# A change to a kernel

A Trainium2 kernel in raw Bass. Each change is traced through the code before it is run; then its result is given, and at the end why.

## The inputs

The reference program's inputs, by name, type and shape:

~~~text
x: float32 [2, 1024, 256]
ctx_768: float32 [2, 77, 192]
L0_attn_Wq: float32 [256, 256]
L0_attn_Wk: float32 [256, 256]
L0_attn_Wv: float32 [256, 256]
L0_attn_Wo: float32 [256, 256]
L0_attn_last_k_init: float32 [63, 16, 16]
L0_attn_last_v_init: float32 [63, 16, 16]
L0_xattn_w_q: float32 [256, 1024]
L0_xattn_w_k: float32 [192, 1024]
L0_xattn_w_v: float32 [192, 1024]
L0_xattn_w_out: float32 [1024, 256]
L0_xattn_b_out: float32 [256]
L0_ffn_shared_w1: float32 [256, 1024]
L0_ffn_shared_b1: float32 [1024]
L0_ffn_shared_w2: float32 [1024, 256]
L0_ffn_shared_b2: float32 [256]
L0_ffn_router_w: float32 [256, 8]
L0_ffn_router_b: float32 [8]
L0_ffn_exp_w1: float32 [8, 256, 1024]
L0_ffn_exp_b1: float32 [8, 1024]
L0_ffn_exp_w2: float32 [8, 1024, 256]
L0_ffn_exp_b2: float32 [8, 256]
~~~

## The kernel

This version passes the check below. Parts that the changes do not touch are left out, as marked.

~~~python
import numpy as np
import concourse.bass as bass
from concourse import mybir
from concourse.alu_op_type import AluOpType as ALU
ACT = mybir.ActivationFunctionType
AX = mybir.AxisListType
F32 = mybir.dt.float32
F32R = mybir.dt.float32r
BF16 = mybir.dt.bfloat16
I32 = mybir.dt.int32
U32 = mybir.dt.uint32
P = 128
# ... lines 13 to 15 left out
class Region:
    def __init__(self, nc, start, end):
        self.nc, self.at, self.end = nc, start, end
    def place(self, name, shape, dtype):
        size = int(np.prod(shape[1:])) * (2 if dtype == BF16 else 4)
        t = self.nc.alloc_sbuf_tensor_at(name, shape, dtype, offset=self.at)
# ... lines 22 to 28 stand in the diff
        if k < len(beside):
            beside[k]()
    with eng.Fori(lag // 2, pairs) as j:
        body(base + j * 2, 0, [True] * stages)
# ... lines 33 to 38 stand in the diff
    TOK = B * L
    NT = TOK // P
    TB = L // P
    W1, H, DH = last_k.shape
    W = W1 + 1
    DC = D // P
    CK, CD = ctx.shape[1:]
    XA = xq.shape[1]
    XH = 16
    XD = XA // XH
# ... lines 49 to 52 left out
    E, _, FF = ew1.shape
    KF = FF // P
# ... lines 55 to 62 left out
    of = out.rearrange("b l d -> (b l) d").rearrange("(t p) d -> p t d", p=P)
    base = (nc.sbuf_base + 63) // 64 * 64
    top = nc.sbuf_usable_end
    keep = Region(nc, base, base + 24 * 1024)
    X = keep.place("X", [P, NT, D], F32)
    ident = keep.place("ident", [P, P], F32)
    identb = keep.place("identb", [P, P], BF16)
    ones = keep.place("ones", [P, P], BF16)
    before = keep.place("before", [P, P], BF16)
# ... lines 72 to 75 left out
    shared_b1 = keep.place("shared_b1", [P, KF], F32)
    rb_all = keep.place("rb_all", [P, E], F32)
    r1 = keep.at
# ... lines 79 to 84 left out
    GT = 2
    GN = GT * P
    GROUPS = NT // GT
    FRONT = 4
    reg = Region(nc, r1, r3)
# ... lines 90 to 93 left out
    reg = Region(nc, r2, r3)
# ... lines 95 to 98 left out
    reg = Region(nc, r3, top)
# ... lines 100 to 108 left out
    r3b = reg.at
# ... lines 110 to 113 left out
    idle = Region(nc, r1 + 4 * WN, r2)
# ... lines 115 to 125 left out
    reg = Region(nc, r1, r2)
# ... lines 127 to 133 left out
    reg = Region(nc, r3b, top)
    VZ = P + 2 * CK + P
    VB = reg.place("VB", [P, HP, B, VZ], F32)
    reg = Region(nc, r2, r3)
# ... lines 138 to 141 left out
    reg = Region(nc, r3, top)
# ... lines 143 to 154 left out
    cum = [reg.place(f"cum{i}", [P, E], BF16) for i in range(2)]
# ... lines 156 to 163 left out
    r3c = reg.at
    XN3c = reg.place("XN3c", [P, D], F32)
    xn2 = reg.place("xn2", [P, D], F32)
    xt2h = reg.place("xt2h", [P, DC, P], F32R)
# ... lines 168 to 173 stand in the diff
    x3t = reg.place("x3t", [P, DC, P], F32)
# ... lines 175 to 184 stand in the diff
    fxl = reg.place("fxl", [P, DC, P], F32R)
    hact = reg.place("hact", [P, FF], F32)
    y_sb = reg.place("y_sb", [P, D], F32)
    e8 = [reg.place(f"e8_{i}", [P, NT, E], F32) for i in range(2)]
    p2 = [reg.place(f"p2_{i}", [P, NT, 2], F32) for i in range(2)]
    s16 = [reg.place(f"s16_{i}", [P, NT], F32) for i in range(3)]
    reg = Region(nc, r1 + 4 * WN + 8 * WN, r3)
    ya = reg.place("ya", [P, NT, D], F32)
    yb = reg.place("yb", [P, NT, D], F32)
# ... lines 194 to 200 stand in the diff
        return sems[name]
    def split_product(pe, o, left, right, start, stop):
        (lh, ll), (rh, rl) = left, right
        pe.matmul(o, lh, rh, start=start, stop=False)
# ... lines 205 to 207 left out
    def pass_waits(eng):
        eng.sem_inc(passed, 1)
    ld = {n: sem("ld_" + n) for n in ("x", "w4", "ctx", "last", "lastv", "xq", "xk", "xv", "xo",
                                      "small", "biases")}
# ... lines 212 to 218 left out
    a_names = ("ln", "xn", "xT", "xh", "xl", "q", "kv", "hq", "lq", "hk", "lk", "v", "v0", "vp", "qT", "qE", "qO",
               "kT", "kA", "kB", "S", "max", "exp", "rq", "nrm", "tr", "ev0", "ev1", "pv", "oh", "ol", "op", "x1")
    a = {n: sem("a_" + n) for n in a_names}
    a_k0 = sem("a_k0")
    c_names = ("ln", "xn", "xT", "xh", "xl", "S", "max", "exp", "rd", "nrm", "pT", "ph", "pl", "o",
               "x2", "ln3", "xn3", "x3c", "x3T", "x3", "lg", "lgc", "wh", "wl", "b2",
               "sel", "rk", "dst")
    c = {n: sem("c_" + n) for n in c_names}
    rt, rt_act, rt_pe, rt_idx, rt_done = (sem(n) for n in ("rt", "rt_act", "rt_pe", "rt_idx", "rt_done"))
# ... lines 228 to 231 left out
    f_names = ("xT", "xh", "xl", "up", "add", "act", "hT", "hh", "hl", "dn", "y")
    f = {n: sem("f_" + n) for n in f_names}
    f_x, f_st = sem("f_x"), sem("f_st")
    h_names = ("xT", "xh", "xl", "up", "act", "hh", "hl", "dn", "y")
# ... lines 236 to 238 left out
    g_add, g_done = sem("g_add"), sem("g_done")
    credited = [*a.values(), *c.values(), *f.values(), f_st]
    C = CREDIT
# ... lines 242 to 250 left out
    def _(sp):
        for n, w in enumerate((wq, wk, wv, wo)):
            sp.dma_start(w4[:, n, :, :], w.rearrange("(c p) i -> p c i", p=P)).then_inc(ld["w4"], 16)
        sp.wait_ge(made_steps, 11)
        sp.dma_start(lastk[1:W, :, :], last_k).then_inc(ld["last"], 16)
        sp.dma_start(ctx_sb[:, :, :], ctx.rearrange("b k d -> k b d")).then_inc(ld["ctx"], 16)
        sp.dma_start(vinit[W + 1:P, :], last_v.rearrange("w h d -> w (h d)")).then_inc(ld["lastv"], 16)
        sp.dma_start(xq_sb[:, :, :], xq.rearrange("(c p) n -> p c n", p=P)).then_inc(ld["xq"], 16)
        for t, w, s in ((xk_sb, xk, "xk"), (xv_sb, xv, "xv")):
            sp.dma_start(t[:, 0, :], w[0:P, :]).then_inc(ld[s], 16)
            sp.dma_start(t[0:CD - P, 1, :], w[P:CD, :]).then_inc(ld[s], 16)
        sp.dma_start(xo_sb[:, :, :], xo.rearrange("(c p) n -> p c n", p=P)).then_inc(ld["xo"], 16)
        sp.dma_start(X[:, :, :], xf).then_inc(ld["x"], 16)
        sp.wait_ge(p_pe, CHUNKS)
        sp.dma_start(raw[:, 0:DC * FF].rearrange("p (c f) -> p c f", c=DC),
                     sw1.rearrange("(c p) f -> p c f", p=P)).then_inc(ld_raw, 16)
        sp.dma_start(raw[:, DC * FF:].rearrange("p (c n) -> p c n", c=KF),
                     sw2.rearrange("(c p) n -> p c n", p=P)).then_inc(ld_raw, 16)
        slot_tiles = slots.rearrange("(t p) d -> t p d", p=P)
        def clear(t, n):
            sp.dma_start(slot_tiles[bass.ds(t, n)].rearrange("t p d -> p t d"),
                         zeros[:, :].unsqueeze(1).broadcast_to([P, n, D])).then_inc(zeroed, 16)
        with sp.Fori(0, NT) as t:
            sp.wait_ge(a["S"], C + t * 4)
            clear(t * E, E)
        clear(NT * E, 2)
        sp.wait_ge(a["x1"], C + NT)
        sp.dma_start(shared_b2[:, :], sb2.rearrange("(o n) -> o n", o=1).broadcast_to([P, D])).then_inc(ld["biases"], 16)
        sp.wait_ge(c["o"], C + NT)
        for e in range(2):
            sp.dma_start(b1_all[:, e, :], eb1[e].rearrange("(o n) -> o n", o=1).broadcast_to([P, FF])).then_inc(ld_b, 16)
            sp.dma_start(b2_all[:, e, :], eb2[e].rearrange("(o n) -> o n", o=1).broadcast_to([P, D])).then_inc(ld_b, 16)
        sp.wait_ge(scattered, 16 * 2 * NT)
        sp.wait_ge(rt_done, 1)
        total = sp.value_load(ends[0:1, E - 1:E], min_val=2 * E, max_val=BLOCKS)
        def place_of(i):
            return sp.value_load(table[0:1, bass.ds(i, 1)], min_val=0, max_val=SLOTS - 1)
        def load_block(i):
            at = place_of(i)
            sp.dma_start(xf_sb[:, :], slot_tiles[bass.ds(at, 1)].rearrange("t p d -> p (t d)")).then_inc(f_x, 16)
        def store_block(i):
            at = place_of(i)
            sp.dma_start(slot_tiles[bass.ds(at, 1)].rearrange("t p d -> p (t d)"), y_sb[:, :]).then_inc(f_st, 16)
        load_block(0)
        sp.wait_ge(f["xT"], C + 1)
        load_block(1)
        sp.wait_ge(f["xT"], C + 2)
        load_block(2)
        with sp.Fori(1, total) as i:
            sp.wait_ge(f["xT"], C + i + 2)
            load_block(i + 2)
            sp.wait_ge(f["y"], C + i)
# ... lines 303 to 308 stand in the diff
            body(k, k, [n <= k for n in range(3)] + [True] * 2)
        for b in range(B):
            with eng.Fori(b * TB // 2 + 1, (b + 1) * TB // 2 - (b + 1) // B) as j:
                body(j * 2, 0, [True] * 5)
                body(j * 2 + 1, 1, [True] * 5)
            if b + 1 < B:
                for k in range(2):
                    body((b + 1) * TB + k, k, [True] * 5, b + 1)
        for k in range(2):
            body(NT - 2 + k, k, [True] * 3 + [k == 0, False])
        for k in range(2):
            body(NT + k, k, [n > k for n in range(3)] + [False] * 2)
# ... lines 321 to 323 left out
    def _(pool):
# ... lines 325 to 327 left out
        def did(ins):
            nonlocal steps
# ... lines 330 to 335 left out
        did(pool.memset(ones[:, :], 1.0))
# ... lines 337 to 345 left out
        for m in (ident, identb):
            did(pool.affine_select(out=m[:, :], in_=m[:, :], compare_op=ALU.not_equal, fill=1.0,
                                   base=0, pattern=[[-1, P]], channel_multiplier=1))
        did(pool.affine_select(out=before[:, :], in_=before[:, :], compare_op=ALU.is_gt, fill=0.0,
                               base=0, pattern=[[1, P]], channel_multiplier=-1))
        for n, base in ((0, 0), (2, -HB)):
            own, prev = window[:, n, :, 0, :], window[:, n, :, 1, :]
            did(pool.affine_select(out=own, in_=own, compare_op=ALU.is_ge, fill=MASKED, base=base,
                                   pattern=[[0, 4], [-1, HB]], channel_multiplier=1))
            did(pool.affine_select(out=prev, in_=prev, compare_op=ALU.is_ge, fill=MASKED, base=-1 - base,
# ... lines 356 to 359 left out
        for half in range(2):
            did(pool.tensor_copy(window[:, 1, :, half, :], window[:, 0, :, 1 - half, :]))
# ... lines 362 to 364 left out
        pool.wait_ge(ld["lastv"], 16)
# ... lines 366 to 440 left out
        def cross(i, par, on):
# ... lines 442 to 445 left out
            if on[1]:
# ... lines 447 to 451 left out
                pool.tensor_tensor(low, raw[:, part], high.bitcast(F32), ALU.subtract).then_inc(c["wl"], 1)
                if t == NT - 1:
                    pool.wait_ge(c["wl"], C + NT)
                    load_half(0, 0)
                    load_half(0, 1)
            if on[5]:
                pool.wait_ge(c["xn3"], C + i - 4)
                xt = X[:, bass.ds(i - 5, 1), :].rearrange("p t d -> p (t d)")
# ... lines 460 to 464 left out
            if on[7]:
                t = i - 7
                pool.wait_ge(c["dst"], C + t + 1)
                pool.wait_ge(c["x3c"], C + t + 1)
# ... lines 469 to 471 left out
        pool.wait_ge(ld["biases"], 32)
        pool.wait_ge(zeroed, 16 * (NT + 1))
        pool.wait_ge(rt_idx, 3)
        for i in range(NT + 7):
            cross(i, i % 2, [0 <= i - n < NT for n in range(8)])
        pool.wait_ge(c["o"], C + NT)
        pool.wait_ge(rt_done, 1)
        for e in range(E):
            place = 1 + e % 2
            if e >= 2:
                gone = pool.value_load(ends[0:1, e - 2:e - 1], min_val=2, max_val=BLOCKS)
                pool.wait_ge(f["up"], gone * 2 + C)
# ... lines 484 to 502 left out
        for t in range(NT):
            for k, y in enumerate((ya, yb)):
                pool.indirect_dma_start(y[:, t, :], None, slots,
                                        bass.IndirectOffsetOnAxis(dest[:, t, k:k + 1], 0)).then_inc(g_y[t], 16)
    self_qkv, self_s, self_t = PQ[0], PQ[1], PQ[2]
    self_o = PQ[3][:, 0, :]
    self_m = PQ[3][:, 1, 0:D]
    BANKS = ((PQ[0][:, 0, :], 0, 6), (PQ[0][:, 1, :], 6, 12), (PQ[1][:, 0, :], 12, XH))
    cross_x = PQ[1][:, 1, 0:D]
    cross_t = (PQ[2][:, 0, :], PQ[2][:, 1, :], PQ[3][:, 0, :])
    TCH = ((0, 4), (4, 8), (8, FC))
    cross_o = PQ[3][:, 1, 0:D]
    cross_l = PQ[3][:, 1, 512 - E:512]
    cross_x3 = PQ[1][:, 1, D:2 * D]
    up = PQ[0]
    down_t = PQ[1]
    down_y = PQ[2][:, 0, 0:D]
    ffn_x = PQ[2][:, 1, 0:D]
# ... lines 521 to 526 stand in the diff
    def _(pe):
        def begins(n):
            if n >= 4:
                pe.wait_ge(p_act, n - 3)
                pe.wait_ge(p_dve, n - 3)
            return PQ[n % 4]
        pe.wait_ge(made_steps, 14)
        pe.wait_ge(ld["w4"], 64)
        for ch in range(DC):
# ... lines 536 to 548 left out
        pe.wait_ge(ld["ctx"], 16)
# ... lines 550 to 561 left out
        pe.wait_ge(ld["xq"], 16)
        for ch in range(2):
# ... lines 564 to 571 left out
        for first, w_sb, s in ((CH_K, xk_sb, "xk"), (CH_V, xv_sb, "xv")):
            pe.wait_ge(ld[s], 32)
            for ch in range(2):
                ps = begins(first + ch)
                for p in range(4):
                    o = ps[:, p // 2, p % 2 * B * CK:(p % 2 + 1) * B * CK]
                    at = (4 * ch + p) * P
                    pe.matmul(o, w_sb[:, 0, at:at + P], cT[:, 0, :], start=True, stop=False)
                    last = pe.matmul(o, w_sb[0:CD - P, 1, at:at + P], cT[0:CD - P, 1, :], start=False, stop=True)
# ... lines 581 to 583 left out
        for n in range(8):
            b, ch, half = n // 4, n // 2 % 2, n % 2
            ps = begins(CH_A + n)
            for p in range(4):
                last = pe.matmul(ps[:, p // 2, p % 2 * 2 * CK:(p % 2 + 1) * 2 * CK],
                                 wqT[:, 4 * half + p, ch * P:(ch + 1) * P], KB[:, b, 4 * half + p, :],
                                 start=True, stop=True)
            last.then_inc(p_pe, 1)
        pe.wait_ge(ld["xo"], 16)
        pe.wait_ge(p_act, CH_V + 2)
        pe.wait_ge(p_dve, CH_V + 2)
        for n, (b, c0) in enumerate(VW_CH):
            ps = begins(CH_VW + n)
            for ch in range(c0, min(c0 + 4, FC)):
# ... lines 598 to 600 left out
                for p in over:
                    at = P + ch * P - 2 * CK * p
# ... lines 603 to 624 left out
        def self_attention(i, par, on, starts=0):
            def scores(s):
# ... lines 627 to 634 left out
                pe.wait_ge(a["exp"], n - 1)
# ... lines 636 to 678 left out
            if on[0]:
                pe.wait_ge(a["xh"], C + i + 1)
                pe.wait_ge(a["xl"], C + i + 1)
# ... lines 682 to 692 left out
            if on[0]:
                pe.wait_ge(a["lq"], C + i + 1)
                if on[3]:
                    pe.wait_ge(a["xl"], C + i + 2)
# ... lines 697 to 722 left out
        def cross(i, par, on):
            if on[2]:
                batch = bass.ds((i - 2) // TB, 1)
                pe.wait_ge(c["xh"], C + i - 1)
                pe.wait_ge(c["xl"], C + i - 1)
                for k, (ps, h0, h1) in enumerate(BANKS):
                    pe.wait_ge(c["exp"], C + (i - 3) * 3 + k + 1)
# ... lines 730 to 734 left out
            if on[1]:
                pe.wait_ge(c["xn"], C + i)
                pe.wait_ge(c["xl"], C + i - 1)
# ... lines 738 to 741 left out
            if on[4]:
                batch = bass.ds((i - 4) // TB, 1)
                pe.wait_ge(c["x2"], C + i - 4)
                pe.wait_ge(c["lgc"], C + i - 5)
                pe.wait_ge(c["dst"], C + i - 6)
                for k, (c0, c1) in enumerate(TCH):
                    pe.wait_ge(c["pl"], C + (i - 4) * 3 + k + 1)
# ... lines 749 to 753 left out
            if on[5]:
                pe.wait_ge(c["xn3"], C + i - 4)
                if on[1]:
                    pe.wait_ge(c["xl"], C + i)
# ... lines 758 to 761 left out
            if on[3]:
                pe.wait_ge(c["nrm"], C + i - 2)
                flat = prob2[1 - par][:, :, :].rearrange("p h k -> p (h k)")
                for k, (c0, c1) in enumerate(TCH):
                    pe.wait_ge(c["pl"], C + (i - 4) * 3 + k + 1)
# ... lines 767 to 770 left out
            if on[5]:
                pe.wait_ge(c["x3"], C + i - 4)
                if on[4]:
                    pe.wait_ge(c["x2"], C + i - 3)
                pe.wait_ge(c["lgc"], C + i - 5)
                pe.wait_ge(c["dst"], C + i - 6)
# ... lines 777 to 779 left out
            if on[6]:
                pe.wait_ge(c["sel"], C + i - 5)
                pe.wait_ge(c["dst"], C + i - 6)
                if on[4]:
# ... lines 784 to 805 stand in the diff
                        left = [wts[:, 0, part, at:at + P] for part in range(2)]
                        o = bank[:, k * GN:(k + 1) * GN]
                        pe.matmul(o, left[0], gxh[:, ch, :], start=ch == 0, stop=False)
# ... lines 809 to 816 stand in the diff
                        pe.wait_ge(h["hl"], 4 * g + k // 2 + 1)
                    rows = slice(m * P, (m + 1) * P)
                    last = split_product(pe, bank, (hth[:, k, rows], htl[:, k, rows]),
# ... lines 820 to 825 stand in the diff
                for ch in range(DC):
                    at = ch * FF + n * 512
                    last = split_product(pe, up[:, n, :], (fxh[:, ch, :], fxl[:, ch, :]),
                                         [wts[:, place, part, at:at + 512] for part in range(2)], ch == 0, ch == 1)
                last.then_inc(f["up"], 1)
# ... lines 831 to 835 left out
        def routed_down(e, i):
            place = 1 + e % 2
            pe.wait_ge(f["hl"], C + i * 2 + 2)
            pe.wait_ge(f["y"], C + i)
            for k in range(KF):
                at = DC * FF + k * D
                last = split_product(pe, down_y, (hth[:, k, 0:P], htl[:, k, 0:P]),
                                     [wts[:, place, part, at:at + D] for part in range(2)], k == 0, k == KF - 1)
            last.then_inc(f["dn"], 1)
        def routed_turns(i):
            for n in range(2):
                pe.wait_ge(f["act"], C + i * 2 + n + 1)
# ... lines 848 to 861 stand in the diff
        routed_transposes(0)
        begin = 0
        for e in range(E):
            end = pe.value_load(ends[0:1, e:e + 1], min_val=2 * (e + 1), max_val=BLOCKS)
            pe.wait_ge(w1_split, e + 1)
            pe.wait_ge(f["xl"], C + begin + 1)
# ... lines 868 to 873 left out
            with pe.Fori(begin + 1, end) as i:
                pe.wait_ge(f["xl"], C + i + 1)
# ... lines 876 to 882 left out
        for g in range(FRONT, GROUPS):
            group_up(g)
            if g + 1 < GROUPS:
                group_transposes(g + 1)
            group_down(g)
    @block.scalar
    def _(act):
        def copy(o, i, scale=1.0):
            return nc.scalar.activation(o, i, ACT.Copy, scale=scale)
        act.dma_start(rw_sb[:, :, :], rw.rearrange("(c p) e -> p c e", p=P)).then_inc(ld["small"], 16)
        act.dma_start(rb_all[:, :], rb.rearrange("(o n) -> o n", o=1).broadcast_to([P, E])).then_inc(ld["small"], 16)
        act.dma_start(b_out[:, :], xb.rearrange("(o n) -> o n", o=1).broadcast_to([P, D])).then_inc(ld["small"], 16)
        act.dma_start(shared_b1[:, :], sb1.rearrange("(k p) -> p k", p=P), allow_slow_non_contiguous=True).then_inc(ld["biases"], 16)
        act.wait_ge(made_steps, 14)
        act.wait_ge(ld["last"], 16)
        copy(ks[0:W, :, 0:16].bitcast(F32R), lastk[:, :, :]).then_inc(ks_hi, 1)
        for ch in range(DC):
            act.wait_ge(p_pe, CH_WT + ch + 1)
            copy(WTh[:, ch, :], PQ[CH_WT + ch][:, :, :].rearrange("p a n -> p (a n)")[:, 0:3 * D]).then_inc(p_act, 1)
        act.wait_ge(p_pe, CH_WO + 1)
        copy(WOh[:, :, :].rearrange("p (a g) n -> p a (g n)", a=2), PQ[CH_WO][:, :, :]).then_inc(p_act, 1)
        act.wait_ge(p_pe, CH_CT + 1)
        copy(cT[:, 0, :], PQ[CH_CT % 4][:, 0, 0:B * CK]).then_inc(p_act, 1)
        act.wait_ge(p_pe, CH_KI + 1)
        copy(kinit[:, 0:4, :], PQ[CH_KI % 4][:, 0, 0:4 * W].rearrange("p (a w) -> p a w", a=4)).then_inc(p_act, 1)
        for ch in range(2):
            act.wait_ge(p_pe, CH_WQ + ch + 1)
            copy(wqT[:, 4 * ch:4 * ch + 2, :], PQ[(CH_WQ + ch) % 4][:, 0, :].rearrange("p (a d) -> p a d", a=2)).then_inc(p_act, 1)
        act.wait_ge(kv_made, 2)
        for first in (CH_K, CH_V):
            for ch in range(2):
                act.wait_ge(p_pe, first + ch + 1)
                for q in range(2):
                    for r in range(2):
                        half = slice(r * XD, (r + 1) * XD)
                        src = PQ[(first + ch) % 4][half, 0, q * B * CK:(q + 1) * B * CK].rearrange("p (b k) -> p b k", b=B)
                        p = 4 * ch + q
                        if first == CH_K:
                            last = copy(KB[half, :, p, r * CK:(r + 1) * CK], src, XD ** -0.5)
                        else:
                            last = copy(VB[half, p, :, P + r * CK:P + (r + 1) * CK], src)
                last.then_inc(p_act, 1)
        for n in range(8):
            b, ch, half = n // 4, n // 2 % 2, n % 2
            act.wait_ge(p_pe, CH_A + n + 1)
            copy(Ah[:, b, ch, half * HALF:(half + 1) * HALF].rearrange("p (a n) -> p a n", a=2),
                 PQ[(CH_A + n) % 4][:, :, 0:HALF // 2]).then_inc(p_act, 1)
        for n, (b, c0) in enumerate(VW_CH):
            act.wait_ge(p_pe, CH_VW + n + 1)
            ps = PQ[(CH_VW + n) % 4]
            if c0 == 0:
                act.wait_ge(vw_biased, b + 1)
            if c0 + 4 <= FC:
                last = copy(VWh[:, b, c0:c0 + 4, :].rearrange("p (a c) d -> p a (c d)", a=2), ps[:, :, :])
# ... lines 937 to 943 left out
        def x_high(t):
            copy(xth[:, :, :], self_qkv[:, 0, D:2 * D].rearrange("p (c n) -> p c n", c=DC)).then_inc(a["xh"], 1)
        def self_attention(i, par, on, starts=0):
            def exponentials(s):
# ... lines 948 to 952 left out
                for j in range(4):
                    u = 4 * s + j
                    last = nc.scalar.activation(prob[s][:, j, :], self_s[:, s % 2, j * P:(j + 1) * P], ACT.Exp,
                                                bias=negm[:, q, u:u + 1], accum_out=den[:, q, u:u + 1])
                last.then_inc(a["exp"], 1)
            def evicted(s):
# ... lines 959 to 964 left out
                copy(pt[1][:, :, :].rearrange("p j n -> p (j n)"), self_t[:, 1, :]).then_inc(a["ev1"], 1)
            def stack_high(o, half, scale, done):
                src = self_qkv[:, half, 0:D].rearrange("p (h d) -> p h d", h=H)
                copy(o.bitcast(F32R), src.unsqueeze(2).broadcast_to([P, H, 2, DH]), scale).then_inc(done, 1)
# ... lines 969 to 979 left out
            if on[2]:
                act.wait_ge(a["pv"], C + (i - 1) * 4)
                act.wait_ge(a["op"], C + i - 2)
                copy(oth[:, :, :, :].rearrange("p c b n -> p b c n"), self_o.rearrange("p (b c n) -> p b c n", b=2, c=4)).then_inc(a["oh"], 1)
            exponentials(1)
            exponentials(2)
            if on[0]:
                act.wait_ge(a["qT"], C + i * 2 + 2)
                copy(Q[par][0:HB, :, :, 0, :].rearrange("p c b n -> p (c b) n"), self_qkv[0:HB, :, :].rearrange("p a (c n) -> p (a c) n", n=HB)).then_inc(a["qE"], 1)
            evicted(1)
            if on[0]:
                act.wait_ge(a["kT"], C + i * 2 + 1)
                act.wait_ge(a["S"], C + (i - 1) * 4 + 2)
                copy(K[:, 0:4, par:par + 3:2, :], self_qkv[:, 0, :].rearrange("p (c e n) -> p c e n", c=4, e=2)).then_inc(a["kA"], 1)
# ... lines 994 to 998 left out
        def cross(i, par, on):
            if on[6]:
                act.wait_ge(c["xn3"], C + i - 5)
                copy(XN3[:, bass.ds(i - 6, 1), :].rearrange("p t d -> p (t d)"), XN3c[:, :]).then_inc(c["x3c"], 1)
# ... lines 1003 to 1005 left out
            for k, (ps, h0, h1) in enumerate(BANKS):
                if on[2]:
                    act.wait_ge(c["max"], C + (i - 2) * 3 + k + 1)
                    for h in range(h0, h1):
                        last = nc.scalar.activation(prob2[par][:, h, :], ps[:, (h - h0) * CK:(h - h0 + 1) * CK], ACT.Exp,
                                                    bias=negm2[:, h:h + 1], accum_out=den2[:, 0, h:h + 1])
                    last.then_inc(c["exp"], 1)
                if on[1] and k == 0:
                    act.wait_ge(c["xT"], C + i)
                    act.wait_ge(c["S"], C + (i - 1) * 3)
                    copy(xt2h[:, :, :], cross_x.rearrange("p (c n) -> p c n", c=DC)).then_inc(c["xh"], 1)
            if on[5]:
                act.wait_ge(c["x3T"], C + i - 4)
                copy(x3t[:, :, :], cross_x3.rearrange("p (c n) -> p c n", c=DC)).then_inc(c["x3"], 1)
            if on[3]:
                act.wait_ge(c["o"], C + i - 3)
                for k, (c0, c1) in enumerate(TCH):
                    act.wait_ge(c["pT"], C + (i - 3) * 3 + k + 1)
                    if k < 2:
                        last = copy(pth[:, c0:c1, :], cross_t[k].rearrange("p (a n) -> p a n", a=4))
                    else:
# ... lines 1027 to 1061 stand in the diff
            nc.scalar.activation(hact[:, n * 512:(n + 1) * 512], up[:, n, :], ACT.Gelu).then_inc(f["act"], 1)
        def routed_x(i):
            act.wait_ge(f["xT"], C + i + 1)
            copy(fxh[:, :, :], ffn_x.rearrange("p (c n) -> p c n", c=DC)).then_inc(f["xh"], 1)
        def routed(i):
# ... lines 1067 to 1069 left out
            for n in range(2):
                act.wait_ge(f["hT"], C + i * 2 + n + 1)
                copy(hth[:, 4 * n:4 * n + 4, 0:P], down_t[:, n, :].rearrange("p (a n) -> p a n", a=4)).then_inc(f["hh"], 1)
# ... lines 1073 to 1075 left out
        with act.Fori(0, total) as i:
            routed(i)
        act.wait_ge(f["dn"], C + total)
        for g in range(FRONT, GROUPS):
# ... lines 1080 to 1088 stand in the diff
            return dve.tensor_tensor(o, whole, high.bitcast(F32), ALU.subtract)
        dve.memset(KB[:, :, :, :], 0.0).then_inc(kv_made, 1)
        dve.memset(VB[:, :, :, :], 0.0).then_inc(kv_made, 1)
        dve.wait_ge(ld["w4"], 64)
# ... lines 1093 to 1099 left out
        less_high(ks[0:W, :, 16:32], lastk[:, :, :], ks[0:W, :, 0:16]).then_inc(ks_lo, 1)
        for ch in range(DC):
            dve.wait_ge(p_act, CH_WT + ch + 1)
            less_high(WTl[:, ch, :], PQ[CH_WT + ch][:, :, :].rearrange("p a n -> p (a n)")[:, 0:3 * D], WTh[:, ch, :]).then_inc(p_dve, 1)
        dve.wait_ge(p_act, CH_WO + 1)
        less_high(WOl[:, :, :].rearrange("p (a g) n -> p a (g n)", a=2), PQ[CH_WO][:, :, :],
                  WOh[:, :, :].rearrange("p (a g) n -> p a (g n)", a=2)).then_inc(p_dve, 1)
        dve.wait_ge(p_pe, CH_CT + 1)
        dve.tensor_copy(cT[0:CD - P, 1, :], PQ[CH_CT % 4][0:CD - P, 1, 0:B * CK]).then_inc(p_dve, 1)
        dve.wait_ge(p_pe, CH_KI + 1)
        dve.tensor_copy(kinit[:, 4:8, :], PQ[CH_KI % 4][:, 1, 0:4 * W].rearrange("p (a w) -> p a w", a=4)).then_inc(p_dve, 1)
        for ch in range(2):
            dve.wait_ge(p_pe, CH_WQ + ch + 1)
            dve.tensor_copy(wqT[:, 4 * ch + 2:4 * ch + 4, :], PQ[(CH_WQ + ch) % 4][:, 1, :].rearrange("p (a d) -> p a d", a=2)).then_inc(p_dve, 1)
        dve.wait_ge(kv_made, 2)
        for first in (CH_K, CH_V):
            for ch in range(2):
                dve.wait_ge(p_pe, first + ch + 1)
                for q in range(2):
                    for r in range(2):
                        half = slice(r * XD, (r + 1) * XD)
                        src = PQ[(first + ch) % 4][half, 1, q * B * CK:(q + 1) * B * CK].rearrange("p (b k) -> p b k", b=B)
                        p = 4 * ch + 2 + q
                        if first == CH_K:
                            last = dve.tensor_scalar(KB[half, :, p, r * CK:(r + 1) * CK], src, XD ** -0.5, None, ALU.mult)
                        else:
                            last = dve.tensor_copy(VB[half, p, :, P + r * CK:P + (r + 1) * CK], src)
                last.then_inc(p_dve, 1)
        for n in range(8):
            b, ch, half = n // 4, n // 2 % 2, n % 2
            cols = slice(half * HALF, (half + 1) * HALF)
            dve.wait_ge(p_act, CH_A + n + 1)
            less_high(Al[:, b, ch, cols].rearrange("p (a n) -> p a n", a=2), PQ[(CH_A + n) % 4][:, :, 0:HALF // 2],
                      Ah[:, b, ch, cols].rearrange("p (a n) -> p a n", a=2)).then_inc(p_dve, 1)
        for n, (b, c0) in enumerate(VW_CH):
            ps = PQ[(CH_VW + n) % 4]
            if c0 == 0:
                dve.wait_ge(ld["small"], 48)
# ... lines 1138 to 1140 left out
            if c0 + 4 <= FC:
                last = less_high(VWl[:, b, c0:c0 + 4, :].rearrange("p (a c) d -> p a (c d)", a=2), ps[:, :, :],
                                 VWh[:, b, c0:c0 + 4, :].rearrange("p (a c) d -> p a (c d)", a=2))
            else:
                less_high(VWl[:, b, c0, :], ps[:, 0, 0:D], VWh[:, b, c0, :])
                last = less_high(VWl[0:FLAST, b, c0 + 1, :], ps[0:FLAST, 0, D:2 * D], VWh[0:FLAST, b, c0 + 1, :])
# ... lines 1147 to 1163 left out
        dve.wait_ge(ld["x"], 16)
# ... lines 1165 to 1175 left out
        def x_low(t):
            dve.wait_ge(a["xh"], C + t + 1)
            less_high(xtl[:, :, :], self_qkv[:, 0, D:2 * D].rearrange("p (c n) -> p c n", c=DC), xth[:, :, :]).then_inc(a["xl"], 1)
        def self_attention(i, par, on, starts=0):
            def peaks(s):
# ... lines 1181 to 1184 left out
                dve.tensor_reduce(negm[:, q, 4 * s:4 * s + 4], self_s[:, s % 2, :].rearrange("p (j n) -> p j n", j=4),
                                  AX.X, ALU.max, negate=True).then_inc(a["max"], 1)
            def inverse_sums(s):
# ... lines 1188 to 1191 left out
                dve.wait_ge(a["exp"], C + t * 4 + s + 1)
# ... lines 1193 to 1208 left out
            if on[0]:
# ... lines 1210 to 1213 left out
                less_high(ks[:, :, 16:32], self_qkv[:, 1, 0:D].rearrange("p (h d) -> p h d", h=H), ks[:, :, 0:16]).then_inc(a["lk"], 1)
# ... lines 1215 to 1221 left out
            if on[2]:
                dve.wait_ge(a["oh"], C + i - 1)
                less_high(otl[:, :, :, :].rearrange("p c b n -> p b c n"), self_o.rearrange("p (b c n) -> p b c n", b=2, c=4),
# ... lines 1225 to 1251 left out
        dve.wait_ge(ld["small"], 48)
        done = 0
        def route(ins):
            nonlocal done
# ... lines 1256 to 1261 stand in the diff
                    return
                dve.wait_ge(c["ph"], C + (i - 4) * 3 + k + 1)
                c0, c1 = TCH[k]
                if k < 2:
                    last = less_high(ptl[:, c0:c1, :], cross_t[k].rearrange("p (a n) -> p a n", a=4), pth[:, c0:c1, :])
                else:
                    less_high(ptl[:, c0, :], cross_t[k][:, 0:P], pth[:, c0, :])
                    last = less_high(ptl[0:FLAST, c0 + 1, :], cross_t[k][0:FLAST, P:2 * P], pth[0:FLAST, c0 + 1, :])
                last.then_inc(c["pl"], 1)
            def peak(k):
# ... lines 1272 to 1274 left out
                dve.wait_ge(c["exp"], C + (i - 3) * 3 + k + 1)
                dve.wait_ge(c["S"], C + (i - 2) * 3 + k + 1)
                dve.tensor_reduce(negm2[:, h0:h1], ps[:, 0:(h1 - h0) * CK].rearrange("p (h k) -> p h k", k=CK),
                                  AX.X, ALU.max, negate=True).then_inc(c["max"], 1)
            if on[7]:
                dve.wait_ge(c["rk"], C + i - 6)
                n_slot = route(dve.tensor_tensor(slot8[:, :], rank_ps, base8[:, :], ALU.add))
# ... lines 1282 to 1286 left out
            if on[7]:
                dve.wait_ge(rt, n_slot)
# ... lines 1289 to 1293 left out
            if on[7]:
                dve.wait_ge(rt, n_prod)
                with nc.allow_low_precision(reason="slot numbers are whole and small"):
                    dve.tensor_reduce(dest[:, i - 7, :], prod[:, :, :], AX.X, ALU.add).then_inc(c["dst"], 1)
            if on[6]:
                dve.wait_ge(rt, n_best)
# ... lines 1300 to 1305 stand in the diff
                                                besti[:, 0:2].unsqueeze(2).broadcast_to([P, 2, E]), ALU.is_equal))
            peak(1)
            if on[6]:
                dve.wait_ge(rt, n_hot)
                dve.tensor_tensor(sel[:, :], hot[:, 0, :], hot[:, 1, :], ALU.add).then_inc(c["sel"], 1)
            peak(2)
            if on[6]:
                dve.wait_ge(c["sel"], C + t + 1)
                counted = route(dve.tensor_tensor(cum[(t + 1) % 2][:, :], cum[t % 2][:, :], sel[:, :], ALU.add))
                assert t < NT - 1 or counted == RT_COUNTED
            if on[1]:
                dve.wait_ge(c["xh"], C + i)
                less_high(xt2l[:, :, :], cross_x.rearrange("p (c n) -> p c n", c=DC), xt2h[:, :, :]).then_inc(c["xl"], 1)
            if on[5]:
                dve.wait_ge(c["x3c"], C + i - 5)
# ... lines 1321 to 1324 left out
            if on[4]:
# ... lines 1326 to 1328 left out
                dve.tensor_tensor(xt, cross_o, xt, ALU.add).then_inc(c["x2"], 1)
                dve.wait_ge(c["x2"], C + t + 1)
                moments3(t)
                variance3(t)
            if on[2]:
                dve.wait_ge(c["exp"], C + (i - 1) * 3)
# ... lines 1335 to 1339 left out
        moments3, variance3, normalized3 = layer_norm_steps(XN3c[:, :], tile_of, stats3, c["ln3"], c["x3T"])
        dve.memset(cum[0][:, :], 0.0)
        for m in sums:
            dve.memset(m[:, 0:E], 0.0)
# ... lines 1344 to 1349 stand in the diff
        def gates_shifted():
            dve.tensor_tensor(shifted, logits[:, :, :], first.broadcast_to([P, NT, E]), ALU.subtract).then_inc(gt, 1)
            dve.tensor_tensor(p2[0][:, :, :], best[:, :, 0:2], first.broadcast_to([P, NT, 2]), ALU.subtract).then_inc(gt, 1)
        def gates():
            gated = GT_SHIFTED
            def step(ins):
                nonlocal gated
# ... lines 1357 to 1360 left out
            step(dve.tensor_reduce(total, expd, AX.X, ALU.add))
# ... lines 1362 to 1367 left out
        def blocks_of_experts():
            def step(ins):
                dve.wait_ge(rt, route(ins))
            dve.wait_ge(rt_pe, 1)
            with nc.allow_low_precision(reason="whole numbers"):
                step(dve.tensor_scalar(countsi[0][:, :], total_ps[0:1, :], float(P - 1), None, ALU.add))
# ... lines 1374 to 1376 left out
            for n, span in enumerate((1, 2, 4)):
                old, new = sums[n % 2], sums[1 - n % 2]
                step(dve.tensor_tensor(new[:, E:], old[:, E:], old[:, E - span:2 * E - span], ALU.add))
            end = sums[1][:, E:]
            over = [1, BLOCKS + 2, E]
            dve.tensor_tensor(ends[:, :], end, sums[1][:, 0:E], ALU.add)
            step(dve.tensor_tensor(later[:, :, :], iotab[:, :].unsqueeze(2).broadcast_to(over), end.unsqueeze(1).broadcast_to(over), ALU.is_ge))
# ... lines 1384 to 1413 stand in the diff
            less_high(fxl[:, :, :], ffn_x.rearrange("p (c n) -> p c n", c=DC), fxh[:, :, :]).then_inc(f["xl"], 1)
        def routed_rows(e, i):
            dve.wait_ge(f["dn"], C + i + 1)
            dve.wait_ge(f_st, i * 16 + C)
            dve.tensor_tensor(y_sb[:, :], down_y, b2_all[:, e % 2, :], ALU.add).then_inc(f["y"], 1)
        def routed(e, i, rows):
            for n in range(2):
                dve.wait_ge(f["up"], C + i * 2 + n + 1)
                dve.tensor_tensor(up[:, n, :], up[:, n, :], b1_all[:, e % 2, n * 512:(n + 1) * 512], ALU.add).then_inc(f["add"], 1)
# ... lines 1423 to 1425 left out
            for n in range(2):
                dve.wait_ge(f["hh"], C + i * 2 + n + 1)
                less_high(htl[:, 4 * n:4 * n + 4, 0:P], down_t[:, n, :].rearrange("p (a n) -> p a n", a=4),
                          hth[:, 4 * n:4 * n + 4, 0:P]).then_inc(f["hl"], 1)
# ... lines 1430 to 1439 left out
            with dve.Fori(begin + 1, end) as i:
                routed(e, i, e)
            begin = end
        routed_rows(E - 1, begin - 1)
        def combine(t):
            dve.wait_ge(g_y[t], 32)
# ... lines 1446 to 1466 stand in the diff
        'L0_xattn_b_out', 'L0_ffn_shared_w1', 'L0_ffn_shared_b1', 'L0_ffn_shared_w2', 'L0_ffn_shared_b2',
        'L0_ffn_router_w', 'L0_ffn_router_b', 'L0_ffn_exp_w1', 'L0_ffn_exp_b1', 'L0_ffn_exp_w2',
        'L0_ffn_exp_b2']
_OUTS = [((2, 1024, 256), 'float32')]
def kernel(**inputs):
# ... lines 1472 to 1481 left out
    for i, (shape, dtype) in enumerate(_OUTS):
# ... lines 1483 to 1487 left out
~~~

## The check

Each version is built for the chip and then run in the instruction-level simulator with its race detector on. The run must end, and the outputs must be finite and agree with the reference within bounds. A version can fail by a data race, a semaphore race, a deadlock, NaN or inf, wrong values, a read of memory that it has not written, or a refusal by the build. The simulator fills memory that was never written with NaN and refuses most reads of bytes that still belong to an earlier tile. The race detector takes semaphore waits and drains, with what follows from them, as order. Queue order serves between TensorE's matmuls and transposes, except in the row-tile case below; on another engine it does not order a compute instruction's write after an earlier compute instruction's read, whatever the distance. It also counts as data races, when nothing orders them, two engines on one PSUM bank and 32-partition quadrant, reads included; two matmuls from different row tiles of one tiling mode into one bank and quadrant; and two Pool instructions in which different Q7 cores both read or both write the same 16 partitions, the cores being counted from each operand's start partition. A wait on an engine's compute instruction covers its earlier compute instructions. Most reads of SBUF or PSUM bytes last written under another tensor's name are refused, padding included.

## Change 1, to the kernel above

~~~diff
--- before.py
+++ after.py
@@ -22,7 +22,7 @@
         self.at += (size + 63) // 64 * 64
         assert self.at <= self.end, (name, self.at, self.end)
         return t
-def sweep(eng, base, pairs, body, stages=3, beside=()):
+def sweep(eng, base, pairs, body, stages=3, beside=(), behind=()):
     lag = stages // 2 * 2
     for k in range(lag):
         body(base + k, k % 2, [n <= k for n in range(stages)])
@@ -33,6 +33,8 @@
         body(base + j * 2 + 1, 1, [True] * stages)
     for k in range(stages - 1):
         body(base + pairs * 2 + k, k % 2, [n > k for n in range(stages)])
+        if k < len(behind):
+            behind[k]()
 def decoder_layer(nc, x, ctx, wq, wk, wv, wo, last_k, last_v, xq, xk, xv, xo, xb,
                   sw1, sb1, sw2, sb2, rw, rb, ew1, eb1, ew2, eb2, out):
     B, L, D = x.shape
@@ -168,6 +170,7 @@
     xt2l = reg.place("xt2l", [P, DC, P], F32R)
     negm2 = reg.place("negm2", [P, XH], F32)
     den2 = reg.place("den2", [P, 2, XH], F32)
+    r3p = reg.at
     prob2 = [reg.place(f"prob2_{i}", [P, XH, CK], F32) for i in range(2)]
     pth = reg.place("pth", [P, FC, P], F32R)
     ptl = reg.place("ptl", [P, FC, P], F32R)
@@ -175,10 +178,11 @@
     stats2 = reg.place("stats2", [P, 16], F32)
     stats3 = reg.place("stats3", [P, 16], F32)
     shared_b2 = reg.place("shared_b2", [P, D], F32)
-    reg = Region(nc, r3c, top)
+    reg = Region(nc, reg.at, top)
     gxh = reg.place("gxh", [P, DC, GN], F32R)
     gxl = reg.place("gxl", [P, DC, GN], F32R)
     hth = reg.place("hth", [P, KF, GN], F32R)
+    reg = Region(nc, r3p, top)
     htl = reg.place("htl", [P, KF, GN], F32R)
     xf_sb = reg.place("xf_sb", [P, D], F32)
     fxh = reg.place("fxh", [P, DC, P], F32R)
@@ -194,7 +198,7 @@
     PQ = [nc.alloc_psum_tensor(f"PQ{i}", [P, 2, 512], F32) for i in range(4)]
     GT_SHIFTED = 2
     RT_COUNTED = 6 * NT - 2
-    rank_ps, total_ps = PQ[3][:, 1, 512 - 2 * E:512 - E], PQ[3][:, 0, 512 - E:512]
+    rank_ps, total_ps = PQ[3][:, 1, 512 - 2 * E:512 - E], PQ[3][:, 1, D:D + E]
     sems = {}
     def sem(name):
         sems[name] = nc.alloc_semaphore(name)
@@ -303,6 +307,10 @@
             store_block(i - 1)
         sp.wait_ge(f["y"], C + total)
         store_block(total - 1)
+        for t in range(NT):
+            sp.wait_ge(g_add, 2 * (t + 1))
+            sp.wait_ge(h["y"], t + 1)
+            sp.dma_start(of[:, t, :], X[:, t, :]).then_inc(g_done, 16)
         sp.wait_ge(g_done, 16 * NT)
     def sweep_self_attention(eng, body):
         for k in range(2):
@@ -521,6 +529,10 @@
     pair_banks = (PQ[0][:, 0, :], PQ[0][:, 1, :], PQ[1][:, 0, :], PQ[1][:, 1, :])
     tile_banks = (PQ[2][:, 0, 0:D], PQ[3][:, 0, 0:D])
     group_x = PQ[2][:, 1, :]
+    def up_banks(g):
+        return pair_banks if g else (*pair_banks[:3], PQ[3][:, 0, :])
+    def turned_bank(g):
+        return group_x if g else PQ[1][:, 0, :]
     def tile_of(t):
         return X[:, bass.ds(t, 1), :].rearrange("p t d -> p (t d)")
     @block.tensor
@@ -784,22 +796,22 @@
                     pe.wait_ge(c["x2"], C + i - 3)
                 pe.matmul(rank_ps, before[:, :], sel[:, :], start=True, stop=False)
                 pe.matmul(rank_ps, ones[:, :], cum[par][:, :], start=False, stop=True).then_inc(c["rk"], 1)
-        pe.wait_ge(ld["small"], 48)
-        sweep(pe, 0, NT // 2, cross, 7)
-        pe.wait_ge(rt, RT_COUNTED)
-        pe.wait_ge(c["pl"], C + 3 * NT)
-        pe.matmul(total_ps, ones[:, :], cum[0][:, :], start=True, stop=True).then_inc(rt_pe, 1)
         def group_transposes(g):
-            pe.wait_ge(c["x3c"], C + NT)
+            if g == 0:
+                pe.wait_ge(c["exp"], C + 3 * NT)
+            if g == 1:
+                pe.wait_ge(c["pl"], C + 3 * NT)
+            pe.wait_ge(c["x3c"], C + GT * (g + 1))
             pe.wait_ge(h["xl"], g)
             for m in range(GT):
                 for ch in range(DC):
-                    last = pe.transpose(group_x[:, ch * GN + m * P:ch * GN + (m + 1) * P],
+                    last = pe.transpose(turned_bank(g)[:, ch * GN + m * P:ch * GN + (m + 1) * P],
                                         XN3[:, GT * g + m, ch * P:(ch + 1) * P], ident[:, :])
             last.then_inc(h["xT"], 1)
-        def group_up(g):
+        def group_up(g, pairs=range(4)):
             pe.wait_ge(h["xl"], g + 1)
-            for pair, bank in enumerate(pair_banks):
+            for pair in pairs:
+                bank = up_banks(g)[pair]
                 for k in range(2):
                     for ch in range(DC):
                         at = ch * FF + (2 * pair + k) * P
@@ -809,8 +821,9 @@
                         pe.matmul(o, left[0], gxl[:, ch, :], start=False, stop=False)
                         last = pe.matmul(o, left[1], gxh[:, ch, :], start=False, stop=ch == 1)
                 last.then_inc(h["up"], 1)
-        def group_down(g):
-            for m, bank in enumerate(tile_banks):
+        def group_down(g, tiles=range(GT)):
+            for m in tiles:
+                bank = tile_banks[m]
                 pe.wait_ge(h["y"], GT * (g - 1) + m + 1) if g else None
                 for k in range(KF):
                     if m == 0 and k % 2 == 0:
@@ -820,6 +833,19 @@
                                          [wts[:, 0, part, DC * FF + k * D:DC * FF + (k + 1) * D] for part in range(2)],
                                          k == 0, k == KF - 1)
                 last.then_inc(h["dn"], 1)
+        def first_up():
+            pe.wait_ge(c["wl"], C + NT)
+            group_up(0, (0, 1))
+        def second_up():
+            pe.wait_ge(c["pl"], C + 3 * NT)
+            group_up(0, (2, 3))
+            group_transposes(1)
+            group_down(0, (0,))
+        pe.wait_ge(ld["small"], 48)
+        sweep(pe, 0, NT // 2, cross, 7, behind=(lambda: None, lambda: group_transposes(0), first_up, second_up))
+        pe.wait_ge(rt, RT_COUNTED)
+        pe.wait_ge(c["dst"], C + NT)
+        pe.matmul(total_ps, ones[:, :], cum[0][:, :], start=True, stop=True).then_inc(rt_pe, 1)
         def routed_up(e):
             place = 1 + e % 2
             for n in range(2):
@@ -848,14 +874,10 @@
                 for k in range(4):
                     last = pe.transpose(down_t[:, n, k * P:(k + 1) * P], hact[:, (4 * n + k) * P:(4 * n + k + 1) * P], ident[:, :])
                 last.then_inc(f["hT"], 1)
-        pe.wait_ge(c["wl"], C + NT)
-        pe.wait_ge(c["x2"], C + NT)
-        pe.wait_ge(c["x3c"], C + NT)
-        group_transposes(0)
-        for g in range(FRONT):
+        group_down(0, (1,))
+        for g in range(1, FRONT):
             group_up(g)
-            if g + 1 < GROUPS:
-                group_transposes(g + 1)
+            group_transposes(g + 1)
             group_down(g)
         pe.wait_ge(rt_done, 1)
         pe.wait_ge(h["y"], GT * FRONT)
@@ -1027,35 +1049,46 @@
                         copy(pth[:, c0, :], cross_t[k][:, 0:P])
                         last = copy(pth[0:FLAST, c0 + 1, :], cross_t[k][0:FLAST, P:2 * P])
                     last.then_inc(c["ph"], 1)
-        sweep(act, 0, NT // 2, cross, 7)
         def group(g):
             act.wait_ge(h["xT"], g + 1)
-            copy(gxh[:, :, :].rearrange("p c n -> p (c n)"), group_x).then_inc(h["xh"], 1)
+            copy(gxh[:, :, :].rearrange("p c n -> p (c n)"), turned_bank(g)).then_inc(h["xh"], 1)
         def group_high(g, pair):
             act.wait_ge(h["act"], 2 * (4 * g + pair) + 2)
             if g:
                 act.wait_ge(h["dn"], GT * g)
-            copy(hth[:, 2 * pair:2 * pair + 2, :].rearrange("p k n -> p (k n)"), pair_banks[pair]).then_inc(h["hh"], 1)
+            copy(hth[:, 2 * pair:2 * pair + 2, :].rearrange("p k n -> p (k n)"), up_banks(g)[pair]).then_inc(h["hh"], 1)
+        def gelu(g, pair):
+            act.wait_ge(h["up"], 4 * g + pair + 1)
+            for k in range(2):
+                half = up_banks(g)[pair][:, k * GN:(k + 1) * GN]
+                kf = 2 * pair + k
+                nc.scalar.activation(half, half, ACT.Gelu, bias=shared_b1[:, kf:kf + 1]).then_inc(h["act"], 1)
         def group_gelu(g):
-            for pair, bank in enumerate(pair_banks):
-                act.wait_ge(h["up"], 4 * g + pair + 1)
-                for k in range(2):
-                    half = bank[:, k * GN:(k + 1) * GN]
-                    kf = 2 * pair + k
-                    nc.scalar.activation(half, half, ACT.Gelu, bias=shared_b1[:, kf:kf + 1]).then_inc(h["act"], 1)
+            for pair in range(4):
+                gelu(g, pair)
                 if pair:
                     group_high(g, pair - 1)
             group_high(g, 3)
+        def first_gelu():
+            gelu(0, 0)
+            gelu(0, 1)
+            group_high(0, 0)
+            group_high(0, 1)
+        def second_gelu():
+            gelu(0, 2)
+            gelu(0, 3)
+            group_high(0, 2)
+            group_high(0, 3)
+            group(1)
         act.wait_ge(ld["biases"], 32)
-        group(0)
-        for g in range(FRONT):
+        sweep(act, 0, NT // 2, cross, 7, behind=(lambda: None, lambda: group(0), first_gelu, second_gelu))
+        for g in range(1, FRONT):
             group_gelu(g)
-            if g == 0:
+            if g == 1:
                 act.wait_ge(gt, GT_SHIFTED)
                 nc.scalar.activation(e8[1][:, :, :], e8[0][:, :, :], ACT.Exp).then_inc(rt_act, 1)
                 nc.scalar.activation(p2[1][:, :, :], p2[0][:, :, :], ACT.Exp).then_inc(rt_act, 1)
-            if g + 1 < GROUPS:
-                group(g + 1)
+            group(g + 1)
         def routed_gelu(i, n):
             act.wait_ge(f["add"], C + i * 2 + n + 1)
             act.wait_ge(f["hT"], C + i * 2)
@@ -1080,9 +1113,6 @@
             group_gelu(g)
             if g + 1 < GROUPS:
                 group(g + 1)
-        for t in range(NT):
-            act.wait_ge(g_add, 2 * (t + 1))
-            act.dma_start(of[:, t, :], X[:, t, :]).then_inc(g_done, 16)
     @block.vector
     def _(dve):
         def less_high(o, whole, high):
@@ -1256,6 +1286,13 @@
             done += 1
             ins.then_inc(rt, 1)
             return done
+        def split_group(g):
+            dve.wait_ge(h["xh"], g + 1)
+            less_high(gxl[:, :, :].rearrange("p c n -> p (c n)"), turned_bank(g), gxh[:, :, :].rearrange("p c n -> p (c n)")).then_inc(h["xl"], 1)
+        def group_low(g, pair):
+            dve.wait_ge(h["hh"], 4 * g + pair + 1)
+            less_high(htl[:, 2 * pair:2 * pair + 2, :].rearrange("p k n -> p (k n)"), up_banks(g)[pair],
+                      hth[:, 2 * pair:2 * pair + 2, :].rearrange("p k n -> p (k n)")).then_inc(h["hl"], 1)
         def cross(i, par, on):
             def low(k):
                 if not on[4]:
@@ -1300,6 +1337,11 @@
                 n_index = route(dve.max_index(besti[:, :], best[:, t, :], logits[:, t, :]))
             peak(0)
             low(2)
+            if i == NT + 2:
+                split_group(0)
+            if i == NT + 3:
+                group_low(0, 0)
+                group_low(0, 1)
             if on[6]:
                 dve.wait_ge(rt, n_index)
                 n_hot = route(dve.tensor_tensor(hot[:, :, :], iota8[:, :].unsqueeze(1).broadcast_to([P, 2, E]),
@@ -1344,6 +1386,10 @@
         dve.wait_ge(rt_idx, 3)
         for i in range(NT + 7):
             cross(i, i % 2, [0 <= i - n < NT for n in range(8)])
+            if i == NT + 3:
+                group_low(0, 2)
+                group_low(0, 3)
+                split_group(1)
         shifted, expd = (m[:, :, :] for m in e8)
         total, rtotal, gtotal = (m[:, :] for m in s16)
         first = best[:, :, 0:1]
@@ -1384,30 +1430,23 @@
             step(dve.tensor_tensor(later[:, :, :], later[:, :, :], spare[:, :].unsqueeze(1).broadcast_to(over), ALU.mult))
             step(dve.tensor_reduce(tablef[:, :], later[:, :, :], AX.X, ALU.add))
             dve.tensor_tensor(table[:, :], tablef[:, :], iotab[:, :], ALU.add).then_inc(rt_done, 1)
-        def split_group(g):
-            dve.wait_ge(h["xh"], g + 1)
-            less_high(gxl[:, :, :].rearrange("p c n -> p (c n)"), group_x, gxh[:, :, :].rearrange("p c n -> p (c n)")).then_inc(h["xl"], 1)
-        def group_low(g, pair):
-            dve.wait_ge(h["hh"], 4 * g + pair + 1)
-            less_high(htl[:, 2 * pair:2 * pair + 2, :].rearrange("p k n -> p (k n)"), pair_banks[pair],
-                      hth[:, 2 * pair:2 * pair + 2, :].rearrange("p k n -> p (k n)")).then_inc(h["hl"], 1)
-        def group_rows(g):
+        def group_rows(g, final=False):
             for m, bank in enumerate(tile_banks):
                 t = GT * g + m
+                if final and m:
+                    combine_to(NT)
                 dve.wait_ge(h["dn"], t + 1)
                 dve.wait_ge(c["b2"], C + t + 1)
                 dve.tensor_tensor(X[:, t, :], bank, X[:, t, :], ALU.add).then_inc(h["y"], 1)
-        split_group(0)
         blocks_of_experts()
-        for g in range(FRONT):
-            if g == 0:
-                gates_shifted()
+        gates_shifted()
+        group_rows(0)
+        for g in range(1, FRONT):
             for pair in range(4):
                 group_low(g, pair)
-            if g + 1 < GROUPS:
-                split_group(g + 1)
+            split_group(g + 1)
             group_rows(g)
-            if g == 1:
+            if g == 2:
                 gates()
         def routed_split(i):
             dve.wait_ge(f["xh"], C + i + 1)
@@ -1446,21 +1485,25 @@
             dve.scalar_tensor_tensor(X[:, t, :], ya[:, t, :], gate[:, t, 0:1], X[:, t, :], ALU.mult, ALU.add).then_inc(g_add, 1)
             dve.wait_ge(g_add, 2 * t + 1)
             dve.scalar_tensor_tensor(X[:, t, :], yb[:, t, :], gate[:, t, 1:2], X[:, t, :], ALU.mult, ALU.add).then_inc(g_add, 1)
+        def combine_to(t):
+            nonlocal combined
+            for n in range(combined, t):
+                combine(n)
+            combined = t
         combined = 0
         for g in range(FRONT, GROUPS):
+            final = g == GROUPS - 1
             for pair in range(4):
                 group_low(g, pair)
-            if g + 1 < GROUPS:
+                if final and pair:
+                    combine_to(NT - 5 + pair)
+            if not final:
                 split_group(g + 1)
-            group_rows(g)
-            if g == FRONT:
-                dve.wait_ge(h["y"], GT * FRONT)
-            for t in range(combined, combined + 4):
-                combine(t)
-            combined += 4
-        for t in range(combined, NT):
-            dve.wait_ge(h["y"], t + 1)
-            combine(t)
+            else:
+                combine_to(NT - 1)
+            group_rows(g, final)
+            if not final:
+                combine_to(5 * (g - FRONT + 1) - 3)
     block_ctx.__exit__(None, None, None)
 _INS = ['x', 'ctx_768', 'L0_attn_Wq', 'L0_attn_Wk', 'L0_attn_Wv', 'L0_attn_Wo', 'L0_attn_last_k_init',
         'L0_attn_last_v_init', 'L0_xattn_w_q', 'L0_xattn_w_k', 'L0_xattn_w_v', 'L0_xattn_w_out',
~~~

### Trace

1. The hunks in order.
   - `sweep` gains `behind`.
   - `gxh`, `gxl`, `hth` move behind `shared_b2`; `htl`, `xf_sb` and the rest start at `r3p`, over `prob2`, `pth`, `ptl`.
   - `total_ps` moves to PQ[3] bank 1, columns 256 to 263.
   - SP takes over the output DMAs.
   - `up_banks` and `turned_bank` give group 0 its own banks.
   - PE, ACT and DVE run group 0 inside the tail of the cross sweep.
   - `group_rows` gains `final`; `combine_to` replaces the fixed batches and drops the `h["y"]` waits.

2. Numbers: NT=16, TB=8, D=256, KF=8, GT=2, GROUPS=8, FRONT=4. Names like `ctx_768` and six heads per bank suggest CK near 77, which gives `prob2` about 4928 bytes each and `pth`, `ptl` 5120 each. From `r3p`, `htl` covers 0 to 8192, and the names after it end near 17856, before `x3t` at about 20096. `shared_b2` and `x3t` are not covered. `gxh`, `gxl`, `hth` add 12288 bytes behind `shared_b2`. The total up to `top` cannot be formed from the printed lines.

3. Who still reads `prob2` when `htl` is first written? `group_low(0, 0)` runs in DVE's cross 19 and waits `h["hh"]` 1. That follows ACT's Gelu, which waits `h["up"]` 1, issued by PE after cross 18, where the last `prob2` transposes are. A wait on that matmul covers the transposes. `e8` lies over `ptl`; DVE reaches `gates_shifted` after c["o"] of tile 15. Both are ordered.

4. Bank check for group 0. `group_transposes(0)` writes PQ[1] bank 0 after `c["exp"]` C+48, so the last scores have been read. `gxh` and then `gxl` are made from it, and `h["xl"]` 1 gates `group_up`. Pairs 0 and 1 use PQ[0], also freed by exp. Pair 2 reuses PQ[1] bank 0 after both splits. Pair 3 uses PQ[3] bank 0, the third `cross_t`, after `c["pl"]` C+48. `group_x` and `tile_banks[0]` are the other two `cross_t` banks, under the same wait. PQ[1] bank 1, which `cross_x3` still uses in crosses 20 and earlier, is avoided until group 1. `group_down(0, (1,))` overwrites PQ[3] bank 0 after `hl` 4, when both readers of pair 3 are done.

5. Can the engines block each other? PE: cross 17, transposes 0, cross 18, pairs 0 and 1, cross 19, pairs 2 and 3, transposes 1, down tile 0, cross 20. ACT: cross 17, `group(0)`, cross 18, `first_gelu`, cross 19, `second_gelu` with `group(1)`. DVE: `split_group(0)` in cross 18 behind `low(2)`, two lows in cross 19, two more plus `split_group(1)` after it. PE's cross 18 needs `xn3` of tile 13, made by DVE behind the split; the split needs only transposes 0. PE's first down needs `hl` 4, which needs pairs 2 and 3 and DVE past cross 19; PE has issued everything these need. Transposes 1 precede the down, so `group(1)` is free. No cycle.

6. `total_ps` waits `c["dst"]` C+16, so DVE's last read of `rank_ps` in that bank is done, and the earlier `cross_o` and `cross_l` reads with it. No later phase writes PQ[3] bank 1. `group(1)` overwrites `gxh` only after `h["xT"]` 2, a PE instruction behind all of `group_up(0)`. `act.wait_ge(ld["biases"], 32)` now precedes the sweep; SP's load needs only `a["x1"]`, which is self-attention. Closed.

7. Group 1 onward: PE waits `y` 1 and 2 before refilling the tile banks, and DVE's `group_rows(0)` supplies them after `rt_pe`. ACT's `gt` wait at g==1 is met by `gates_shifted`, before `group_rows(0)`; `gates` follows at g==2.

8. g=4: tiles 0, 1. g=5: up to 6. g=6: up to 11. Does a combine read X rows that `group_rows` wrote without a wait? For tiles 0 to 11 PE's `h["y"]` waits before the next down, followed by DVE's `dn` wait, give the order. At g=7, tiles 12 and 13 were written by `group_rows(6)`. Combines 7 to 11 lie behind it, each with `dve.wait_ge(g_add, 2 * t + 1)`, a wait on a DVE instruction later than those rows. It covers them.

9. The final trip: after pair 3, `combine_to(NT - 1)` runs `combine(14)`. It waits `g_y[14]` 32, writes X[:, 14, :] (`g_add` 29), waits `g_add` 29, and writes it again (`g_add` 30). Next is `group_rows(7, True)`, m=0, t=14: `dve.wait_ge(h["dn"], 15)`, `dve.wait_ge(c["b2"], C + 15)`, then `dve.tensor_tensor(X[:, t, :], bank, X[:, t, :], ALU.add)`. This reads the bytes that the second `scalar_tensor_tensor` wrote. Which wait covers `g_add` 30?

10. `dn` 15 comes from PE's `group_down(7)` tile 0, which waits `hl` up to 32 and `y` 13. `hl` 32 is `group_low(7, 3)`, issued before `combine(13)`, so it says nothing of `combine(14)`. `b2` is Pool's and long met. `g_add` is otherwise waited on only by SP. No drain stands there. The Trainium skill's Vector page states that the DRAIN does not make a same-engine read after write safe. The pair is unordered.

11. Tile 15 repeats it: `final and m` calls `combine_to(16)`, whose last write increments `g_add` to 32; the rows add for t=15 then waits `dn` 16 and `b2` only. `dn` 16 waits `y` 14, again earlier. In the older order the combine came second and had `dve.wait_ge(h["y"], t + 1)`; the reversed order has no counterpart.

12. SP's output waits `g_add` 2(t+1) and `h["y"]` t+1, covering both kinds of write. For tile 14 the b2 write by Pool precedes the combine through later Pool work, whose lines are left out.

13. Weighing: the moved banks, aliases and schedule close. The accesses of X tiles 14 and 15 between the combine and the rows add have no wait on any schedule, and the two DVE instructions are adjacent but for waits that do not cover the first. The forecast is a data race on X in the last group.

Verdict before the run: it fails with a data race (chance of passing: 7 in 100).

### Result

The version failed with a data race.

~~~text
RaceCondition: Single-core race (core 0)
READ(X_49) without proper synchronization with prior op WRITE(X_49) which is DVE instruction #1167, but this READ is only synchronized with DVE instructions through #1166.
Prior Instruction I-10525 : DVE TensorScalarPtr wait:S[g_add]>=29 out=[dt.float32@X_49_set+3584:[[4096, 128], [1, 256]]] in=[dt.float32@yb_166_set+3584:[[4096, 128], [1, 256]], dt.float32@gate_115_set+29:[[32, 128], [1, 1]], dt.float32@X_49_set+3584:[[4096, 128], [1, 256]]] op0=AluOpType.mult reverse0=False op1=AluOpType.add reverse1=False apply_transpose=False is_tensor_scalar_addr=False is_scalar_tensor_tensor=True is_tensor_tensor_scan=False negate_second_output=False  update:S[g_add]++1
Current Instruction I-10528 : DVE TensorTensor wait:S[c_b2]>=79 out=[dt.float32@X_49_set+3584:[[4096, 128], [1, 256]]] in=[dt.float32@PQ2_set:[[1024, 128], [1, 256]], dt.float32@X_49_set+3584:[[4096, 128], [1, 256]]] op=AluOpType.add  update:S[h_y]++1
~~~

## Trying a fix

Steps 9 and 10 found it: I-10525 is the second write of `combine(14)`, g_add 30; I-10528 is the rows add of tile 14, behind c_b2 79 only. Step 11 names tile 15. One `g_add` wait of 2(t+1) in `group_rows`, final trip only, serves both.

~~~diff
--- before.py
+++ after.py
@@ -1436,4 +1436,6 @@
                 if final and m:
                     combine_to(NT)
+                if final:
+                    dve.wait_ge(g_add, 2 * (t + 1))
                 dve.wait_ge(h["dn"], t + 1)
                 dve.wait_ge(c["b2"], C + t + 1)
~~~

Before the adds of tiles 14 and 15, `g_add` must reach 30 and 32. Each count is already issued by the combine just before, so the wait can be met and no later increment is needed. Earlier trips keep their order through `dn` and `y`, and for tiles 12 and 13 through the `g_add` waits of combines 7 to 11. The remaining risk is a fault after tile 14: Pool's bias write of tile 15, whose order rests on left-out lines, or SP's output DMAs. Both look covered. Chance of passing: 88 in 100.

The patched version passed the check.

The run confirms that waits for `g_add` 30 and 32 close tile 14 and leave no fault on tile 15; the patched version was not run on a chip. The patch cures the fault and keeps the new order of combine and rows add. The try's "behind c_b2 79 only" leaves out the wait for `h["dn"]` 15; neither of the two waits covers `g_add` 30. The same wait could stand in `combine_to` after its loop, with more order than needed. The forecast's worry over Pool's write of tile 15 rested on left-out lines.

## Why change 1 failed

The rule comes from the check: on an engine other than TensorE, a same-engine read after write needs a wait or an explicit drain; the Trainium skill's Vector page says that the DRAIN does not make it safe. Before the change all of `group_rows(7)` came before `combine(12)`, whose wait for its own first write covered those rows for `combine(14)` and `combine(15)`.

A chip could be harmed. The page records stale trailing columns when one DVE op copies the tail of a tile that the previous one wrote without a semaphore, and no DVE datapath instruction stands between these two. In that case the reader starts at the tail; here it starts at the first column and covers the whole tile. If `h["dn"]` and `c["b2"]` are already met, no wait holds the read back. Not run on a chip.

The trace in hindsight. The forecast was right. Steps 9 and 10 decided it.

Step 11 is false in "had `dve.wait_ge(h["y"], t + 1)`": four trips of `combined += 4` reach 16, so that loop was empty. Tiles 14 and 15 were protected by the `g_add` waits in `combine(12)` and `combine(13)`, issued after `group_rows(7)`.

Step 11's second fault, tile 15, is real by the code, though the message names only tile 14; the patched version waits there too. Step 2's CK was a guess and step 12 rested on left-out lines. The pass of the patched version supports the steps that closed space, banks and deadlock under this check.

To carry over. When two operations on the same bytes are swapped on one engine whose queue order does not serve, and the second reads what the first wrote, check that a wait or a drain covers the last write of the one now first. A wait inside it for its own earlier write does not, nor does a signal from another engine that depends on older work.
